# A change to a kernel

A Trainium2 kernel in raw Bass. Each change is traced through the code before it is run; then its result is given, and at the end why.

## The inputs

From the reference program:

~~~python
kernel_name = 'mk_sandwich_d1_jaxref_r4_d31c33'
~~~

The reference program's inputs, by name, type and shape:

~~~text
L0_attn_x: float32 [1, 2048, 1024]
L0_attn_Wq: float32 [1024, 1024]
L0_attn_Wkv: float32 [1024, 512]
L0_attn_Wo: float32 [1024, 1024]
L0_attn_bo: float32 [1024]
L0_ffn_gate_Wq: int32 [2752, 512]
L0_ffn_up_Wq: int32 [2752, 512]
L0_ffn_down_Wq: int32 [1024, 1376]
L0_ffn_gate_scale: float32 [2752, 16]
L0_ffn_gate_zero: float32 [2752, 16]
L0_ffn_up_scale: float32 [2752, 16]
L0_ffn_up_zero: float32 [2752, 16]
L0_ffn_down_scale: float32 [1024, 43]
L0_ffn_down_zero: float32 [1024, 43]
~~~

## The kernel

This version passes the check below. Parts that the changes do not touch are left out, as marked.

~~~python
from contextlib import ExitStack
import concourse.bass as bass
from concourse import mybir
P = 128
BANK = 512
F32, F16, BF16, I32 = mybir.dt.float32, mybir.dt.float16, mybir.dt.bfloat16, mybir.dt.int32
ALU = mybir.AluOpType
ACT = mybir.ActivationFunctionType
AX = mybir.AxisListType
EPS = 1e-5
HEADS, GROUPS = 32, 8
QGROUP = 64
# ... lines 13 to 37 left out
class RowNorm:
# ... lines 39 to 47 left out
    def on_vector(self, dve, r, wait_source, source, target, done, halves=None):
# ... lines 49 to 65 left out
        for s in range(2):
            for to, of in ([(target(s), source(s))] if halves is None else
                           [(target(s)[:, half], halves(source(s))[:, half]) for half in range(2)]):
                last = nc.vector.tensor_scalar(to, of, self.mv[:, s, 0:1], self.rstd[:, s:s + 1],
# ... lines 70 to 75 left out
def project_qk(nc, x, wq, wkv, ident, x_hi, x_lo, w_hi, w_lo, wv_hi, wv_lo, qk_hi, qk_lo, sem):
    T, D = x.shape
# ... lines 78 to 94 left out
    with ExitStack() as ctx:
# ... lines 96 to 107 left out
        def of_kind(ap, kind):
            return ap.rearrange("p (g two d) -> p two g d", two=2, g=GROUPS)[:, kind]
        def columns(w, wv, i, kind):
            return (wv[:, i, :] if kind else w[:, i, D:D + VC]).rearrange("p (g d) -> p g d", g=GROUPS)
# ... lines 112 to 186 left out
        def _(act):
# ... lines 188 to 207 left out
            for i in range(KC):
                act.wait_ge(w_loaded[i % WBUF], 32 * (i // WBUF) + 32)
                nc.scalar.activation(w_hi[:, i, 0:D], W[:, i % WBUF, 0:D], ACT.Copy, scale=WS).then_inc(w_cut_hi, 1)
                for kind in range(2):
                    nc.scalar.activation(columns(w_hi, wv_hi, i, kind), of_kind(W[:, i % WBUF, D:], kind),
# ... lines 213 to 215 left out
        def _(dve):
# ... lines 217 to 240 left out
            for i in range(KC):
# ... lines 242 to 244 left out
                for kind in range(2):
                    nc.vector.scalar_tensor_tensor(
                        columns(w_lo, wv_lo, i, kind), of_kind(W[:, i % WBUF, D:], kind), WS, columns(w_hi, wv_hi, i, kind),
                        ALU.mult, ALU.subtract).then_inc(w_cut_lo, 1)
            all_blocks(dve, body)
def attend(nc, x_hi, x_lo, wv_hi, wv_lo, qk_hi, qk_lo, v_sb, ident, identb, causal, ones, c_hi, c_lo, sem):
    T = qk_hi.shape[1]
# ... lines 252 to 323 left out
    with ExitStack() as ctx:
# ... lines 325 to 386 left out
        def _(pe):
# ... lines 388 to 449 left out
            def sums_after(g, s):
                for n, (b, a, c, half, place) in enumerate(sums):
                    if place != s:
# ... lines 453 to 622 left out
        def _(pool):
# ... lines 624 to 652 left out
            for g in range(GROUPS):
                for a, c in pairs:
                    b = steps[a][0]
                    if a == first_of[b]:
                        for earlier, of in cut_at.get(b, []):
                            if g + earlier >= 0:
                                cut_context(g + earlier, of)
# ... lines 660 to 662 left out
def project_context(nc, c_hi, c_lo, wo, bo, x, x1_dram, ident, x2_hi, x2_lo, sem):
    KC, T = c_hi.shape[1], c_hi.shape[2]
    D = KC * P
    PAIRS = T // P // 2
# ... lines 667 to 671 left out
    with ExitStack() as ctx:
# ... lines 673 to 686 left out
        def _(sp):
# ... lines 688 to 698 left out
            with sp.Fori(0, PAIRS - 1) as i:
                store_rows(i)
                load_rows(i + 1)
            store_rows(PAIRS - 1)
            for s in range(2):
                sp.wait_ge(x1_stored[s], 16 * PAIRS)
        @block.tensor
        def _(pe):
# ... lines 707 to 733 left out
            with pe.Fori(2, PAIRS) as i:
# ... lines 735 to 737 left out
            turn(PAIRS - 2)
            turn(PAIRS - 1)
        @block.vector
        def _(dve):
# ... lines 742 to 756 left out
                if not last:
                    dve.wait_ge(x1_done, 2 * i + 1)
                    read_product(i + 1, 0)
                x_norm.on_vector(dve, i, lambda s: dve.wait_ge(x1_done, 2 * i + s + 1), lambda s: X1[:, s, :],
                                 lambda s: XN[:, s, :].rearrange("p (two j q r) -> p two j q r", two=2, r=RUNS, q=P // RUNS),
                                 norm_done,
                                 lambda ap: ap.rearrange("p (j r q two) -> p two j q r", two=2, r=RUNS, q=P // RUNS))
            for k in range(KC):
                dve.wait_ge(wo_cut_hi, k + 1)
                nc.vector.scalar_tensor_tensor(wo_lo[:, k, :], raw[k], WS, wo_hi[:, k, :],
                                               ALU.mult, ALU.subtract).then_inc(wo_cut_lo, 1)
            dve.wait_ge(bo_loaded, 16)
            read_product(0, 0)
            body(0, first=True)
            with dve.Fori(1, PAIRS - 1) as i:
                body(i)
            body(PAIRS - 1, last=True)
            cut_turned(PAIRS - 1)
        @block.scalar
        def _(act):
            def cut_turned(i):
                for s in range(2):
                    act.wait_ge(turned, 2 * i + s + 1)
                    nc.scalar.activation(x2_hi[:, :, tokens(i, s)], XT[:, s, :].rearrange("p (c t) -> p c t", t=P),
                                         ACT.Copy).then_inc(hi_done, 1)
            for k in range(KC):
                act.wait_ge(wo_loaded[k], 16)
                nc.scalar.activation(wo_hi[:, k, :], raw[k], ACT.Copy, scale=WS).then_inc(wo_cut_hi, 1)
            y_norm.on_scalar(act, 0)
            x_norm.on_scalar(act, 0)
            with act.Fori(1, PAIRS) as i:
                y_norm.on_scalar(act, i)
                cut_turned(i - 1)
                x_norm.on_scalar(act, i)
            cut_turned(PAIRS - 1)
        @block.gpsimd
        def _(pool):
            def residual(i, first):
                for s in range(2):
                    if not first:
                        pool.wait_ge(x1_stored[s], 16 * i)
                    pool.wait_ge(x_loaded[s], 16 * i + 16)
                    pool.wait_ge(y_normed, 2 * i + s + 1)
                    nc.gpsimd.tensor_tensor(X1[:, s, :], X[:, s, :], Y[:, s, :], ALU.add).then_inc(x1_done, 1)
            residual(0, True)
            with pool.Fori(1, PAIRS) as i:
                residual(i, False)
def gate_and_up(nc, x2_hi, x2_lo, quantised, wd_hi, wd_lo, h_hi, h_lo, first, sem):
    KC, T = x2_hi.shape[1], x2_hi.shape[2]
    D = KC * P
    NB = T // BANK
    inter = quantised[0][0].shape[1]
    FULL, REST = inter // P, inter % P
    RUN = QGROUP // 2
    JC = D // 2 // P
    assert FULL % 4 == 1 and REST == QGROUP and NB == 4 and D == 2 * BANK and JC == 4
    GATE, UP, DOWN = range(3)
    GS = WS / 4
    in_scale = 1.0 / (XS * GS)
    PLAIN = 5
    pairs = [("gate", 0), ("up", 0), ("rest", FULL), ("gate", 2), ("up", 2)]
    pairs += [(kind, c) for c in range(4, FULL - 1, 2) for kind in ("gate", "up")] + [("both", FULL - 1)]
    PAIRS = len(pairs)
    units = [(q, p) for q in range(PAIRS) for p in range(NB // 2)]
    def role(q):
        return pairs[q][0]
    def tasks_of(q):
        role_, c = pairs[q]
        if role_ == "both":
            return [(GATE, c), (UP, c)]
        return [(None, c)] if role_ == "rest" else [(("gate", "up").index(role_), c + i) for i in range(2)]
    downs = [(m, half) for m in (FULL // 2, FULL // 2 + 1, *range(FULL // 2)) for half in range(2)]
    tasks = [(0, i) + task for i, task in enumerate(tasks_of(0))]
    AT_START = len(tasks)
    beside, task_no, down_in = {}, {(0, i): i for i in range(AT_START)}, {}
    def put(u, task):
        beside.setdefault(u, []).append(len(tasks))
        tasks.append(task)
    for u in units:
        q, p = u
# ... lines 837 to 844 stand in the diff
                put(u, (None, place, DOWN, number))
    assert sum(1 for t in tasks if t[2] == DOWN) == len(downs)
    AHEAD = (PLAIN - 1, 0)
    ahead = beside[PLAIN - 1, 1][0]
    unit_of = {k: u for u, ks in beside.items() for k in ks}
    down_task = [k for k, t in enumerate(tasks) if t[2] == DOWN]
    def fast(q):
        return q >= PLAIN
    def products(q):
        if role(q) == "rest":
            return ["1", "2"]
        if fast(q):
            return ["P1", "P6", "P7", "P5", "P2", "P4", "P3"]
        return ["12", "22", "11", "21"] if q == PLAIN - 1 else ["11", "12", "21", "22"]
    def tiles(q):
        return ["22", "11", "21", "12"] if fast(q) else products(q)
    def silus(q):
        return {"gate": tiles(q), "up": [], "both": ["11", "12"], "rest": tiles(q)}[role(q)]
    def hs(q):
        return {"gate": [], "up": tiles(q), "both": ["21", "22"], "rest": tiles(q)}[role(q)]
    def joins(q):
        return ["U2", "U3", "22", "U4", "11", "21", "12"] if fast(q) else []
    def weight_cuts(q):
        return ["W1"] if role(q) == "rest" else ["W1", "S", "W2"] if fast(q) else ["W1", "W2"]
    def numbered(names):
        return {key: n + 1 for n, key in enumerate((q, p, name) for q, p in units for name in names(q))}
    product_no, silu_no, h_no, join_no = (numbered(f) for f in (products, silus, hs, joins))
    copy_no = {u: n + 1 for n, u in enumerate(u for u in units if fast(u[0]))}
    cut_no = {key: n + 1 for n, key in enumerate((q, name) for q in range(PAIRS) for name in weight_cuts(q))}
    def sums_before(q):
        return 4 * (q - PLAIN)
    bank_of = {key: (n - 1) % 8 for key, n in product_no.items()}
    def last_reader(u, name):
        q, _ = u
        if not fast(q):
            return ("silu", silu_no[u + (name,)]) if role(q) == "gate" else ("h", h_no[u + (name,)])
        if name == "P1":
            return "copy", copy_no[u]
        return "join", join_no[u + ({"P2": "11", "P3": "12", "P4": "21", "P5": "U4", "P6": "U2", "P7": "U3"}[name],)]
    def silu_slot(name):
        return int(name) - 1 if len(name) == 1 else 2 * int(name[0]) + int(name[1]) - 3
    def silu_of(q, name):
        if role(q) == "up":
            return q - 1, name
        return (q, {"21": "11", "22": "12"}[name]) if role(q) == "both" else (q, name)
    slot_user, silu_waits = {}, {}
    for u in units:
        q, p = u
        for name in silus(q):
            silu_waits[u + (name,)] = slot_user.get((p, silu_slot(name)))
        for name in hs(q):
            slot_user[p, silu_slot(silu_of(q, name)[1])] = h_no[u + (name,)]
    def output(q, name):
        if role(q) == "up":
            return pairs[q][1] + int(name[0]) - 1, int(name[1]) - 1
        return pairs[q][1], int(name[-1]) - 1
    def rows_of_words(task):
        _, _, kind, at = task
        if kind != DOWN or downs[at][0] < FULL // 2:
            return P, 2
        return (P, 1) if downs[at][0] == FULL // 2 else (REST, 1)
    def unpacks(task):
        n, planes = rows_of_words(task)
        if planes == 2:
            return [(slice(0, P), 0, False), (slice(0, P), 1, True)]
        return [(slice(0, 3 * RUN), 0, False), (slice(3 * RUN, P), 0, True)] if n == P else [(slice(0, REST), 0, True)]
    def down_loads(number):
        m = downs[number][0]
        if m < FULL // 2:
            return [(0, P, m * P)]
        if m == FULL // 2:
            return [(0, 3 * RUN, m * P), (3 * RUN, RUN, m * P)]
        return [(0, REST, FULL // 2 * P + RUN)]
    def copies(task):
        _, _, kind, at = task
        if kind == DOWN and downs[at][0] >= FULL // 2:
            return sum(1 + 2 * n // RUN for _, n, _ in down_loads(at))
        return 3 if kind is not None else 2 * (1 + 2 * JC)
    def loaded_by(k):
        return 16 * sum(copies(tasks[i]) for i in range(k % 2, k + 1, 2))
    made_beside = {(0, 0): [(0, 0)], (0, 1): [(0, 1)], (1, 0): [(0, 2)], (1, 1): [(0, 3)], (2, 0): [], (2, 1): [],
# ... lines 926 to 929 left out
    cut_hi, cut_lo = sem("e_cut_hi"), sem("e_cut_lo")
# ... lines 931 to 938 left out
    with ExitStack() as ctx:
# ... lines 940 to 954 left out
        def cut_of(name, q, w):
            if name == "S":
                return w[:, q % 2, S1:S4 + 1, :], S[:]
            i = ("W1", "W2").index(name)
# ... lines 959 to 976 left out
        def height(q):
            return REST if role(q) == "rest" else P
# ... lines 979 to 982 left out
            if name in silus(q):
                return SILU[:, p, silu_slot(name), :]
            return H[:, (h_no[u + (name,)] - 1) % 2, :]
        def tile_of(u, name):
            if not fast(u[0]):
                return bank(u, name), product, product_no[u + (name,)]
            return summed_in(u, name), joined, join_no[u + (name,)]
        @block.sync
        def _(sp):
            def load(k):
                slot = k % 2
                if k >= 2:
                    sp.wait_ge(scaled, k - 1)
                _, _, kind, at = tasks[k]
                if kind == DOWN:
                    words, scales, zeros = quantised[DOWN]
                    half = downs[at][1]
                    cols = slice(half * BANK, (half + 1) * BANK)
                    for first, n, row in down_loads(at):
                        g = row // RUN
                        sp.dma_start(RAW[first:first + n, slot, :], words[row:row + n, cols]
                                     ).then_inc(raw_loaded[slot], 16)
                        for table, dst in ((zeros, ZEROS), (scales, SCALES)):
                            if downs[at][0] < FULL // 2:
                                sp.dma_start(dst[:, slot, :], table[g:g + P // RUN, cols].unsqueeze(0)
                                             .broadcast_to([RUN, P // RUN, BANK])).then_inc(raw_loaded[slot], 16)
                            else:
                                for r in range(n // RUN):
                                    sp.dma_start(dst[first + r * RUN:first + (r + 1) * RUN, slot, :],
                                                 table[g + r:g + r + 1, cols].broadcast_to([RUN, BANK])
                                                 ).then_inc(raw_loaded[slot], 16)
                elif kind is not None:
                    words, scales, zeros = quantised[kind]
                    sp.dma_start(RAW[:, slot, :].rearrange("p (j i) -> p j i", j=JC),
                                 words.rearrange("(j p) i -> p j i", p=P)[:, :, at * P:(at + 1) * P]
                                 ).then_inc(raw_loaded[slot], 16)
                    for table, dst in ((zeros, ZEROS), (scales, SCALES)):
                        sp.dma_start(dst[:, slot, :], table[:, at * BANK:(at + 1) * BANK].unsqueeze(0)
                                     .broadcast_to([RUN, P // RUN, BANK])).then_inc(raw_loaded[slot], 16)
                else:
                    for of in (GATE, UP):
                        words, scales, zeros = quantised[of]
                        into = slice(of * REST, (of + 1) * REST)
                        sp.dma_start(RAW[:, slot, :].rearrange("p (j i) -> p j i", j=JC)[:, :, into],
                                     words.rearrange("(j p) i -> p j i", p=P)[:, :, at * P:]
                                     ).then_inc(raw_loaded[slot], 16)
                        for j in range(JC):
                            col = at * BANK + j * REST
                            for table, dst in ((zeros, ZEROS), (scales, SCALES)):
                                sp.dma_start(dst[:, slot, j * P + into.start:j * P + into.stop],
                                             table[:, col:col + REST].unsqueeze(0).broadcast_to([RUN, P // RUN, REST])
                                             ).then_inc(raw_loaded[slot], 16)
            def store_down(number):
                m, half = downs[number]
                n, planes = rows_of_words(tasks[down_task[number]])
                c = 2 * m if planes == 2 else FULL - 1 + m - FULL // 2
                cols = slice(half * BANK, (half + 1) * BANK)
                for buf, done, dram, stored in ((DH, down_hi, wd_hi, down_hi_stored), (DL, down_lo, wd_lo, down_lo_stored)):
                    sp.wait_ge(done, number + 1)
                    sp.dma_start(dram[c * P:c * P + n * planes, cols].rearrange("(c p) d -> p c d", c=planes),
                                 buf[0:n, 0:planes, :]).then_inc(stored, 16)
            for k in range(AT_START + 2):
                load(k)
            for u in units:
                for k in beside.get(u, []):
                    if k + 2 < len(tasks):
                        load(k + 2)
                q, p = u
                if u == units[-1]:
                    sp.wait_ge(product, product_no[units[-2] + ("P5",)])
                    ready_by = 1 + max(downs.index((m, 1)) for m in range(FIRST // 2))
                    sp.wait_ge(down_hi_stored, 16 * ready_by)
                    sp.wait_ge(down_lo_stored, 16 * ready_by)
                    done_by = max(n for (of, _, name), n in h_no.items() if output(of, name)[0] < FIRST)
                    for s in range(2):
                        sp.wait_ge(hi_stored[s], 16 * ((done_by + 1 - s) // 2))
                        sp.wait_ge(lo_stored[s], 16 * ((done_by + 1 - s) // 2))
                    for i, (w, h) in enumerate(((wd_hi, h_hi), (wd_lo, h_lo))):
                        sp.dma_start(first.weights(i), w[0:FIRST * P, :].rearrange("(c p) d -> p c d", p=P)
                                     ).then_inc(first.loaded, 16)
# ... lines 1063 to 1073 stand in the diff
                    c, half = output(q, name)
                    n = height(q)
                    at = slice((2 * p + half) * BANK, (2 * p + half + 1) * BANK)
                    sp.wait_ge(hi_done, i + 1)
                    sp.dma_start(h_hi[c * P:c * P + n, at], HH[0:n, i % 2, :]).then_inc(hi_stored[i % 2], 16)
                    sp.wait_ge(lo_done, i + 1)
                    sp.dma_start(h_lo[c * P:c * P + n, at], HL[0:n, i % 2, :]).then_inc(lo_stored[i % 2], 16)
        @block.tensor
        def _(pe):
            readers = {}
            def bank_free(u, name):
                at = bank_of[u + (name,)]
                if at in readers:
                    signal, value = readers[at]
                    pe.wait_ge(counter[signal], value)
                readers[at] = last_reader(u, name)
            def quarter(u, name, slot, rows, first, last):
                out, (xh, xl), s = bank(u, name), rows, u[0] % 2
                for j in range(JC):
                    wh, wl = (w[:, s, slot, j * P:(j + 1) * P] for w in (w_hi, w_lo))
                    nc.tensor.matmul(out, wh, xh[:, j, :], start=(first and j == 0), stop=False)
                    nc.tensor.matmul(out, wh, xl[:, j, :], start=False, stop=False)
                    done = nc.tensor.matmul(out, wl, xh[:, j, :], start=False, stop=(last and j == JC - 1))
                return done
            def plain(u):
                q, p = u
                for name in products(q):
                    bank_free(u, name)
                    row, col = (0, int(name) - 1) if len(name) == 1 else (int(name[0]) - 1, int(name[1]) - 1)
                    if row:
                        pe.wait_ge(cut_lo, cut_no[q, "W2"])
                    quarter(u, name, (A11, S3)[row], b_of(p, 0, col), True, False)
                    quarter(u, name, (A12, A22)[row], b_of(p, 1, col), False, True).then_inc(product, 1)
            def strassen(u):
                q, p = u
                steps = (("P1", None, A11, b_of(p, 0, 0)), ("P6", "S", S2, t_of(p, 2)), ("P7", "W2", S3, t_of(p, 3)),
                         ("P5", None, S1, t_of(p, 1)), ("P2", None, A12, b_of(p, 1, 0)), ("P4", None, A22, t_of(p, 4)),
                         ("P3", None, S4, b_of(p, 1, 1)))
                for name, weights, slot, rows in steps:
                    bank_free(u, name)
                    if weights:
                        pe.wait_ge(cut_lo, cut_no[q, weights])
                    if q == PLAIN and name == "P6":
                        pe.wait_ge(t_cut_lo, t_no(p, 3, JC - 1))
                    if q == PLAIN and name == "P4":
                        pe.wait_ge(t_cut_lo, t_no(p, 4, JC - 1))
                    quarter(u, name, slot, rows, True, True).then_inc(product, 1)
            for u in units:
                pe.wait_ge(cut_lo, cut_no[u[0], "W1"])
                (strassen if fast(u[0]) else plain)(u)
        @block.vector
        def _(dve):
            def unpack(k):
                slot, (q, i, kind, at) = k % 2, tasks[k]
                n, planes = rows_of_words(tasks[k])
                if k:
                    dve.wait_ge(shifted, k)
                dve.wait_ge(raw_loaded[slot], loaded_by(k))
                for part, plane, odd in unpacks(tasks[k]):
                    if odd:
                        last = nc.vector.tensor_scalar(NIBBLES[part, plane, :], RAW[part, slot, :], 15, None,
                                                       ALU.bitwise_and)
                    else:
                        last = nc.vector.tensor_scalar(NIBBLES[part, plane, :], RAW[part, slot, :], 4, 15,
# ... lines 1138 to 1144 stand in the diff
                dve.wait_ge(unpacked, k + 1)
                nc.vector.tensor_tensor(W[0:n, i, 0:planes, :], NIBBLES[0:n, 0:planes, :],
                                        ZEROS[0:n, slot, :].unsqueeze(1).broadcast_to([n, planes, BANK]),
                                        ALU.subtract).then_inc(shifted, 1)
            def cut_down(number):
                n, planes = rows_of_words(tasks[down_task[number]])
                i = tasks[down_task[number]][1]
                dve.wait_ge(down_hi, number + 1)
                if number:
                    dve.wait_ge(down_lo_stored, 16 * number)
                nc.vector.scalar_tensor_tensor(DL[0:n, 0:planes, :], W[0:n, i, 0:planes, :], WS, DH[0:n, 0:planes, :],
                                               ALU.mult, ALU.subtract).then_inc(down_lo, 1)
            def cut(q, name):
                dve.wait_ge(cut_hi, cut_no[q, name])
                (lo, of), (hi, _) = cut_of(name, q, w_lo), cut_of(name, q, w_hi)
                nc.vector.scalar_tensor_tensor(lo, of, GS, hi, ALU.mult, ALU.subtract).then_inc(cut_lo, 1)
            def make_t1_t2(p, j):
                (b11, l11), (b12, l12), (b22, l22) = ((hi[:, j, :], lo[:, j, :]) for hi, lo in (
                    b_of(p, 0, 0), b_of(p, 0, 1), b_of(p, 1, 1)))
                t1, t2 = t_sum(p, 1, j), t_sum(p, 2, j)
                parts = 3 * (JC * p + j)
                if parts:
                    dve.wait_ge(t_cut_lo, t_no(p, 2, j) - 3)
                nc.vector.tensor_tensor(t1, b12, b11, ALU.subtract).then_inc(t_part, 1)
                nc.vector.tensor_tensor(t2, l12, l11, ALU.subtract).then_inc(t_part, 1)
                dve.wait_ge(t_part, parts + 2)
                nc.vector.tensor_tensor(t1, t1, t2, ALU.add).then_inc(t_made, 1)
                dve.wait_ge(t_made, t_made_no(p, 1, j))
                nc.vector.tensor_tensor(t2, b22, t1, ALU.subtract).then_inc(t_part, 1)
                dve.wait_ge(t_part, parts + 3)
                nc.vector.tensor_tensor(t2, t2, l22, ALU.add).then_inc(t_made, 1)
            def make_t3(p, j):
                (b12, l12), (b22, l22) = ((hi[:, j, :], lo[:, j, :]) for hi, lo in (b_of(p, 0, 1), b_of(p, 1, 1)))
                t3, other, no = t_sum(p, 3, j), P1, JC * p + j
                if no:
                    dve.wait_ge(t_cut_lo, t_no(p, 3, j) - 3)
                    dve.wait_ge(t3_made, no)
                nc.vector.tensor_tensor(t3, b22, b12, ALU.subtract).then_inc(t3_part, 1)
                nc.vector.tensor_tensor(other, l22, l12, ALU.subtract).then_inc(t3_part, 1)
                dve.wait_ge(t3_part, 2 * no + 2)
                nc.vector.tensor_tensor(t3, t3, other, ALU.add).then_inc(t3_made, 1)
            def make_t4(p, j):
                (b21, l21), (c2, d2) = ((hi[:, j, :], lo[:, j, :]) for hi, lo in (b_of(p, 1, 0), t_of(p, 2)))
                t4, other = t_sum(p, 4, j), S[:, 1, :] if p else P1
                parts = 3 * 2 * JC + 2 * (JC * p + j)
                dve.wait_ge(t_cut_lo, t_no(p, 4, j) - 2 if j >= 2 else t_no(0, 4, JC - 1) if p else T_MADE)
                if p:
                    dve.wait_ge(cut_lo, cut_no[PLAIN, "S"])
                if JC * p + j:
                    dve.wait_ge(t_made, t_made_no(p, 4, j) - 1)
                nc.vector.tensor_tensor(t4, b21, c2, ALU.subtract).then_inc(t_part, 1)
                nc.vector.tensor_tensor(other, l21, d2, ALU.subtract).then_inc(t_part, 1)
                dve.wait_ge(t_part, parts + 2)
                nc.vector.tensor_tensor(t4, t4, other, ALU.add).then_inc(t_made, 1)
            def cut_t(p, i, j):
                hi, lo = t_of(p, i)
                dve.wait_ge(t_cut_hi, t_no(p, i, j))
                nc.vector.tensor_tensor(lo[:, j, :], t_sum(p, i, j), hi[:, j, :], ALU.subtract).then_inc(t_cut_lo, 1)
            def gated(u, name):
                q, p = u
                if name not in hs(q):
                    return
                if u == AHEAD and name == hs(q)[-1]:
                    unpack(ahead)
                n, i = height(q), h_no[u + (name,)] - 1
                of, signal, value = tile_of(u, name)
                gate, gate_name = silu_of(q, name)
                if i >= 2:
                    dve.wait_ge(lo_done, i - 1)
                dve.wait_ge(silu_done, silu_no[gate, p, gate_name])
                dve.wait_ge(signal, value)
                up = of[n:2 * n, :] if role(q) == "rest" else of
                nc.vector.scalar_tensor_tensor(H[0:n, i % 2, :], up, HS * in_scale, SILU[0:n, p, silu_slot(gate_name), :],
                                               ALU.mult, ALU.mult).then_inc(h_done, 1)
            def join(u, name):
                q, p = u
                no = join_no[u + (name,)]
                of, with_, out = {"U2": ("P6", P1, U2), "U3": ("P7", U2, U3), "22": ("P5", U3, None),
                                  "U4": ("P5", U2, U2), "11": ("P2", P1, None), "21": ("P4", U3, None),
                                  "12": ("P3", U2, None)}[name]
# ... lines 1225 to 1229 left out
                if name in ("U2", "U3") and u == (PLAIN, 0):
# ... lines 1231 to 1237 left out
                dve.wait_ge(product, product_no[u + (of,)])
                nc.vector.tensor_tensor(out, bank(u, of), with_, ALU.add).then_inc(joined, 1)
            def cut_weights(u):
                q, p = u
                for name in weight_cuts(q + 1)[p:p + 1]:
# ... lines 1243 to 1245 left out
            def plain(u):
                q, p = u
                names = products(q)
                if u in made_beside:
                    if not made_beside[u]:
                        cut_weights(u)
                    for n, (of, j) in enumerate(made_beside[u]):
                        make_t1_t2(of, j)
                        cut_t(of, 1, j)
                        make_t3(of, j)
                        cut_t(of, 2, j)
# ... lines 1257 to 1259 left out
                        cut_t(of, 3, j)
                    for name in names[len(made_beside[u]):]:
                        gated(u, name)
                else:
                    gated(u, names[0])
                    cut(q + 1, weight_cuts(q + 1)[p])
# ... lines 1266 to 1273 left out
                    for name in weight_cuts(q + 1)[2:] if p else []:
                        cut(q + 1, name)
                    gated(u, names[3])
            def strassen(u):
                q, p = u
                cuts = weight_cuts(q + 1) if q + 1 < PAIRS else []
                late = u == (PLAIN, 0)
# ... lines 1281 to 1288 left out
                if role(q) == "up":
# ... lines 1290 to 1310 left out
                if role(q) == "both":
# ... lines 1312 to 1314 left out
            for name in weight_cuts(0):
# ... lines 1316 to 1322 left out
        def _(act):
            def cut(q, name):
                hi, of = cut_of(name, q, w_hi)
# ... lines 1326 to 1329 left out
                else:
                    act.wait_ge(scaled, task_no[q, ("W1", "W2").index(name)] + 1)
                nc.scalar.activation(hi, of, ACT.Copy, scale=GS).then_inc(cut_hi, 1)
# ... lines 1333 to 1341 left out
            def cut_t(p, i, j):
# ... lines 1343 to 1347 left out
                if i == 4:
                    act.wait_ge(product, product_no[PLAIN - 1, p, "22"])
                nc.scalar.activation(hi[:, j, :], t_sum(p, i, j), ACT.Copy).then_inc(t_cut_hi, 1)
            def silu(u, name):
# ... lines 1352 to 1354 left out
                of, signal, value = tile_of(u, name)
# ... lines 1356 to 1359 left out
                nc.scalar.activation(SILU[0:n, p, silu_slot(name), :], of[0:n, :], ACT.Silu, scale=in_scale
                                     ).then_inc(silu_done, 1)
            def lead(u, name):
                q, _ = u
                if name not in hs(q):
# ... lines 1365 to 1371 left out
            def cut_weights(u):
                q, p = u
                for name in weight_cuts(q + 1)[p:p + 1]:
# ... lines 1375 to 1377 left out
            def plain(u):
                q, p = u
                names = products(q)
                if u in made_beside:
                    if not made_beside[u]:
                        cut_weights(u)
                    for n, (of, j) in enumerate(made_beside[u]):
                        cut_t(of, 1, j)
                        cut_t(of, 2, j)
# ... lines 1387 to 1390 left out
                        cut_t(of, 3, j)
                    for name in names[len(made_beside[u]):]:
                        silu(u, name)
                        lead(u, name)
                else:
                    lead(u, names[0])
                    cut(q + 1, weight_cuts(q + 1)[p])
# ... lines 1398 to 1403 left out
                    for name in weight_cuts(q + 1)[2:] if p else []:
                        cut(q + 1, name)
                    lead(u, names[3])
            def strassen(u):
                q, p = u
                cuts = weight_cuts(q + 1) if q + 1 < PAIRS else []
                late = u == (PLAIN, 0)
# ... lines 1411 to 1423 left out
                if role(q) != "both":
# ... lines 1425 to 1438 left out
                if role(q) == "both":
                    lead(u, "22")
            for name in weight_cuts(0):
# ... lines 1442 to 1445 left out
        def _(pool):
# ... lines 1447 to 1452 left out
            def sums(q):
# ... lines 1454 to 1456 left out
                if q == PLAIN:
                    pool.wait_ge(t_cut_lo, T_MADE)
                if q == PLAIN + 1:
                    pool.wait_ge(t_cut_lo, t_no(1, 4, JC - 1))
                if q > PLAIN:
                    pool.wait_ge(cut_lo, cut_no[q - 1, "S"])
# ... lines 1463 to 1478 left out
            for u in units:
# ... lines 1480 to 1483 left out
                if p and q + 1 < PAIRS and fast(q + 1):
                    sums(q + 1)
                for name in hs(q):
                    if u == AHEAD and name == hs(q)[-1]:
                        scale(ahead)
                    trail(u, name)
    return ([(of[s], 16 * (len(h_no) // 2)) for of in (hi_stored, lo_stored) for s in range(2)]
            + [(of, 16 * len(downs)) for of in (down_hi_stored, down_lo_stored)])
class First:
# ... lines 1493 to 1496 left out
    def rows(self, i, of):
        at = FIRST * 2 * BANK + of * FIRST * 2 * P
# ... lines 1499 to 1644 left out
def sandwich_layer(nc, x, wq, wkv, wo, bo, gate_q, up_q, down_q, gate_s, gate_z, up_s, up_z,
                   down_s, down_z, out):
    T, D = x.shape
# ... lines 1648 to 1695 left out
def kernel(**inputs):
# ... lines 1697 to 1702 left out
    for name in INPUTS:
# ... lines 1704 to 1716 left out
        args.append(nc.dram_tensor(name, a.shape, mybir.dt.from_np(a.dtype), kind="ExternalInput").ap())
    args.append(nc.dram_tensor("out", shape[1:], F32, kind="ExternalOutput").ap())
# ... lines 1719 to 1721 left out
~~~

## The check

Each version is built for the chip and then run in the instruction-level simulator with its race detector on. The run must end, and the outputs must be finite and agree with the reference within bounds. A version can fail by a data race, a semaphore race, a deadlock, NaN or inf, wrong values, a read of memory that it has not written, or a refusal by the build. The simulator fills memory that was never written with NaN and refuses most reads of bytes that still belong to an earlier tile.

## Change 1, to the kernel above

~~~diff
--- before.py
+++ after.py
@@ -837,8 +837,8 @@
         if q + 1 < PAIRS and p < len(tasks_of(q + 1)):
             task_no[q + 1, p] = len(tasks)
             put(u, (q + 1, p) + tasks_of(q + 1)[p])
-        places = [1] if p == 0 and q + 1 < PAIRS and q != PLAIN else [0, 1] if q + 1 == PAIRS else []
-        for place in places:
+        for place in {0: [1] if q + 1 < PAIRS and q != PLAIN else [],
+                      1: [0, 1] if role(q + 1) == "rest" else [0] if q < 3 else []}[p] if q + 1 < PAIRS else []:
             number = sum(1 for t in tasks if t[2] == DOWN)
             if number < len(downs):
                 down_in.setdefault(u, []).append(number)
@@ -1063,11 +1063,12 @@
                         for of in range(2):
                             sp.dma_start(first.rows(i, of), h[0:FIRST * P, of * 2 * P:(of + 1) * 2 * P]
                                          .rearrange("(c p) t -> p c t", p=P)).then_inc(first.loaded, 16)
-                if role(q) != "up":
+                downs_first = role(q) != "up" or u in made_beside
+                if downs_first:
                     for number in down_in.get(u, []):
                         store_down(number)
                 for name in hs(q):
-                    if role(q) == "up" and name == hs(q)[2]:
+                    if not downs_first and name == hs(q)[2]:
                         for number in down_in.get(u, []):
                             store_down(number)
                     i = h_no[u + (name,)] - 1
@@ -1138,7 +1139,9 @@
                                                        ALU.logical_shift_right, ALU.bitwise_and)
                 last.then_inc(unpacked, 1)
                 if k >= AT_START:
-                    dve.wait_ge(cut_lo, cut_no[unit_of[k][0], weight_cuts(unit_of[k][0])[-1]])
+                    of, beside_p = unit_of[k]
+                    dve.wait_ge(cut_lo, cut_no[of + 1, "W1"] if kind == DOWN and beside_p and i == 0 else
+                                cut_no[of, weight_cuts(of)[-1]])
                 earlier = [t[3] for t in tasks[:k] if t[2] == DOWN and t[1] == i]
                 if earlier:
                     dve.wait_ge(down_lo, earlier[-1] + 1)
~~~

### Trace

1. Hunks in order.
(a) The placement of DOWN tasks over units changes. This touches `tasks`, `beside`, `down_in`, the W slot `t[1]`, and every count built on task index `k`.
(b) `sync` stores downs before the h rows in every `made_beside` unit, so also in "up" units there.
(c) The vector wait in `unpack` chooses `cut_no[of + 1, "W1"]` for a DOWN in W slot 0 beside p=1. Otherwise it keeps `cut_no[of, last]`. Semaphore: `cut_lo`.
No buffer, bank, shape or operand is new.

2. Does the new placement still place every down? `pairs` has 5 entries, then (FULL-5)/2 values of c with two kinds each, then "both", so PAIRS = FULL+1. `downs` has 2*(FULL//2+2) = FULL+3 entries, since FULL is odd.
Old: q from 0 to PAIRS-2 except 5 gives FULL-1, and the last q gives 2+2, total FULL+3.
New: p=0 gives FULL-1. p=1 gives one at q=0, two at q=1 (`role(2) == "rest"`) and one at q=2, total FULL+3.
The assert holds. At q = PAIRS-1 the trailing `if q + 1 < PAIRS else []` covers the whole expression, so `role(PAIRS)` is never evaluated.

3. First numbers, with AT_START=2:
(0,0): task 2 = weights (1,0) in slot 0, task 3 = down 0 in slot 1.
(0,1): task 4 = weights (1,1) in slot 1, task 5 = down 1 in slot 0.
(1,0): task 6 = rest weights in slot 0, task 7 = down 2 in slot 1.
(1,1): no weights, because `tasks_of(2)` has one entry; task 8 = down 3 in slot 0, task 9 = down 4 in slot 1.
(2,0): task 10 = weights (3,0) in slot 0, task 11 = down 5 in slot 1.
(2,1): task 12 = weights (3,1) in slot 1, task 13 = down 6 in slot 0.
After that there is one down per p=0 unit, in slot 1.
`ahead = beside[4,1][0]` is still the weight task (5,1).

4. Does down 1 overwrite weights of q=1 that are still needed? W slot 0 then holds task 2, read by W1 of q=1. `unpack(5)` has `of, beside_p = (0, 1)` and i=0, so it waits for `cut_no[1, "W1"]`. The vector `cut` itself waits for `cut_hi`, so the ScalarE read of slot 0 is also over when `cut_lo` rises. Both readers are ordered before the subtract into `W[0:n, i, ...]`. The old value, `cut_no[0,"W2"]`, does not itself count W1 of q=1.

5. Down 3 in slot 0 waits for `cut_no[2,"W1"]`, the cut of the rest weights. Down 4 in slot 1 waits for `cut_no[1,"W2"]`, the last reader of the weights (1,1) there. Down 2 had the slot in between; `earlier` gives 2 and the wait is `down_lo >= 3`. `cut_down` reads W and waits for `down_hi`, so both halves of down 2 are finished. Down 6 waits for `cut_no[3,"W1"]`. All three writes are guarded.

6. Do weights that follow a slot-0 down have a guard? Task 6 (slot 0) waits for `cut_no[1,"W2"]` and `down_lo >= 2` from `earlier` = [1]. Task 10 waits for `down_lo >= 4`. The (4,0) weights beside (3,0) wait for `down_lo >= 7`. `earlier` is filtered by slot only, without regard to unit, so slot 0 is treated like slot 1.

7. Can the vector queue wait for its own later instruction? W1 of q+1 is `weight_cuts(q + 1)[p:p + 1]` at p=0, so it belongs to unit (q,0), before the p=1 down of the same q. `cut_weights` at (2,0) runs at once, since `made_beside` is [] there. For (0,0) and (1,0) the exact call is in lines left out, but W1 can only be the p=0 slice. `ahead` is a weight task, so its early unpack keeps the old branch. No self-wait appears.

8. Unit (1,1) is unusual: `weight_cuts(2)[1:2]` is empty, yet it has two downs. If the down cuts sat inside that name loop they would never run. Lines 1243 to 1245 and 1375 to 1377 are left out, so their nesting cannot be read. The printed lines show no omission, and none is assumed.

9. Does storing downs first block `sync`? The affected units are "up" and in `made_beside`: (1,0) and (1,1) as printed. The (4,*) branch with `weight_cuts(q + 1)[2:] if p` fits only q+1=5, so q=4 is the `else` path and keeps the old order unless a hidden entry names it.
In (1,0), h indices are 0..3; in (1,1) they are 4..7. Suppose one `gated` precedes the down cuts in (1,1): i=4 needs `lo_done >= 3`, whose rows were already stored or storable in (1,0). ScalarE and Pool at i=4 need the store of i=2, issued in (1,0). So downs 3 and 4 can be cut while `sync` waits at `store_down(3)`. `cut_down(4)` waits for `down_lo_stored >= 64`, and `store_down(0)` to `store_down(3)` precede it on `sync`. A cycle would need about three h tiles before the down cut; the rule `names[len(made_beside[u]):]` with one entry puts the rest after the loop.

10. Loads: at (1,1) `sync` issues `load(10)` and `load(11)`, waiting for `scaled >= 9` and `>= 10`. These need tasks 8 and 9 unpacked and scaled, which depend on `down_lo >= 3` (unit (1,0)), not on the stores of (1,1). The Pool trails of (1,0) up to i=3 need the store of i=1, issued before. In each RAW slot, `load(k)` follows `scaled >= k-1`, so task k-2 has released it. `loaded_by` sums `copies(tasks[i])` from the new list, ragged downs included, so the waits stay exact. Two loads of one slot are never in flight together.

11. Ragged downs in slot 0: down 1 (P rows, one plane) and down 3 (REST rows, one plane) write `W[0:n, i, 0:planes, :]`. `cut_down` reads the same n and planes, taking i from the task. No unwritten bytes are read.

12. End: the last q has no downs. `down_in.get` yields [] on `sync`; the vector and scalar "both" code is partly left out. The last-unit waits on `down_hi_stored` reach `ready_by`, now stored earlier. The returned total 16*len(downs) is unchanged because all are still stored. Fast units: `sums` reads W for q+1 >= 5, while slot-0 downs stop at q=2, so Pool never meets them.

13. Weighing: the riskiest new access is the subtract of down 1 into W slot 0 over the (1,0) weights. It is closed by the wait for `cut_no[of + 1, "W1"]`, and the return use by the `earlier` wait on `down_lo`. What remains is the hidden position of the down cuts in `plain`, where a fault would be a deadlock. The forecast is a pass.

Verdict before the run: it passes the check (chance of passing: 84 in 100).

### Result

The version passed the check. It also gave the right result on a Trainium2 chip.

## Why change 1 passed

A near version deadlocked:

~~~text
DeadlockException: Deadlock detected!
simulate(): machine quiescent with 6 timeline(s) still parked — deadlock:
  Core 0: ACT waits for SP, SP waits for ACT.
  The program has branches, so an instruction said to be still to come may never run.
  Core 0: ACT is stuck at I-24673 (EventSemaphore, just before kernel.py:1342): e_down_hi_stored (Sem207) is 48 and must be >= 64. SP I-17645 (DMACopy, kernel.py:1042) would add 16, but comes 4 instructions after I-17637, where SP is stuck; 20 more instructions would add to it.
[cut]
~~~

From that version to this one:

~~~diff
--- before.py
+++ after.py
@@ -1064,9 +1064,10 @@
                             sp.dma_start(first.rows(i, of), h[0:FIRST * P, of * 2 * P:(of + 1) * 2 * P]
                                          .rearrange("(c p) t -> p c t", p=P)).then_inc(first.loaded, 16)
-                if role(q) != "up":
+                downs_first = role(q) != "up" or u in made_beside
+                if downs_first:
                     for number in down_in.get(u, []):
                         store_down(number)
                 for name in hs(q):
-                    if role(q) == "up" and name == hs(q)[2]:
+                    if not downs_first and name == hs(q)[2]:
                         for number in down_in.get(u, []):
                             store_down(number)
~~~

The easiest place to break is (1,1), an "up" unit. Because `role(q + 1) == "rest"`, the new placement gives it two downs, numbers 3 and 4.

The DH buffer holds one down. ScalarE may not fill it for down 4 until downs 0 to 3 are stored, which is 16*4 = 64. In the near version, `sync` stored an "up" unit's downs only at `name == hs(q)[2]`, after h rows 4 and 5. The message shows ACT stuck with `e_down_hi_stored` at 48 (downs 0 to 2) and needing 64. SP is stuck 4 instructions before the DMACopy that would add the 16. SP is waiting for ACT, likely for the cut of h row 4, which ACT issues after the down. The message does not name that wait.

`downs_first = role(q) != "up" or u in made_beside` moves `store_down(3)` ahead of the h rows, so `sync` first waits for down 3 only, and 64 is reached. Rows 4 and 5 reuse the buffers of rows 2 and 3, whose stores were issued in (1,0).

The starting kernel kept the late store safely: its "up" units had at most one down each. The deciding rule comes from the code's waits and the message: queues in order, and a one-down buffer between two engines.

The trace in hindsight. The forecast was right. Step 9 decided it, but loosely: it checked the new order and never said that the old order deadlocks with two downs in (1,1).

False in step 9: "downs 3 and 4 can be cut while `sync` waits at `store_down(3)`". Only down 3 can; `cut_down(4)` waits for `down_lo_stored` at 64, which includes down 3's store.

False in step 3: "After that there is one down per p=0 unit". `q != PLAIN` gives (5,0) none, as step 2 counted.

The other counts hold: FULL+3 downs, tasks 2 to 13, h indices 0 to 7. Steps 7, 8 and 9 rested on left-out lines for where the weight and down cuts sit. The pass settles the doubt in step 8 and the absence of a deadlock.

To carry over. When a schedule change puts a second item through a one-item buffer within one unit, check that the queue draining the first item does not first wait for work the filling engine issues after the second.
